# Retiming of the mixer and second-layer routing steps placed inside the expert tile loops (the two `mixing(...)` rows of `WHEN`)

A Trainium2 kernel in raw Bass, reviewed for correctness before it was run.

## The reference

~~~python
import numpy as np
import jax
import jax.numpy as jnp
def _softmax(x, axis=-1):
    return jax.nn.softmax(x, axis=axis)
def _gelu(x):
    return jax.nn.gelu(x, approximate=True)
def _silu(x):
    return jax.nn.silu(x)
def _sigmoid(x):
    return jax.nn.sigmoid(x)
def _layernorm(x, axis=-1, eps=1e-05):
    m = jnp.mean(x, axis=axis, keepdims=True)
    v = jnp.var(x, axis=axis, keepdims=True)
    return (x - m) / jnp.sqrt(v + eps)
def _scatter_add(tgt, idx, src, axis=0):
    return tgt.at[idx].add(src)
def _segment_sum(src, seg, n):
    return jax.ops.segment_sum(src, seg, n)
kernel_name = 'mk_metaformer_d2_conv_nchw512_r4_cc1b7e'
def setup_inputs(seed: int=0):
    np.random.seed(seed)
    _w = jnp.asarray
    def _rec_inputs():
        import jax
        import jax.numpy as jnp
        _gk = jax.random.key(seed)
        x = -7.109e-05 + 0.9999 * jax.random.normal(jax.random.fold_in(_gk, 1), (2, 128, 64, 64), jnp.float32)
        return x
    x = _rec_inputs()
    def _L0_conv_setup():
        import jax, jax.numpy as jnp
        import numpy as np
        B, C, H, W = (2, 128, 64, 64)
        EPS = 1e-05
        def _dwconv(x, k):
            return jax.lax.conv_general_dilated(x, k, window_strides=(1, 1), padding='VALID', dimension_numbers=('NCHW', 'OIHW', 'NCHW'), feature_group_count=x.shape[1])
        def _bn_relu(y, gamma, beta):
            m = jnp.mean(y, axis=(0, 2, 3), keepdims=True)
            v = jnp.var(y, axis=(0, 2, 3), keepdims=True)
            yn = (y - m) * jax.lax.rsqrt(v + EPS)
            return jax.nn.relu(yn * gamma.reshape(1, -1, 1, 1) + beta.reshape(1, -1, 1, 1))
        key = jax.random.key(seed)
        ks = jax.random.split(key, 11)
        inp = {'x': jax.random.normal(ks[0], (B, C, H, W), dtype=jnp.float32), 'w1': jax.random.normal(ks[1], (C, 1, H, 1), dtype=jnp.float32) * 0.05, 'w2': jax.random.normal(ks[2], (C, 1, 1, W), dtype=jnp.float32) * 0.05, 'g1': jax.random.uniform(ks[3], (C,), dtype=jnp.float32) + 0.5, 'b1': jax.random.normal(ks[4], (C,), dtype=jnp.float32) * 0.1, 'g2': jax.random.uniform(ks[5], (C,), dtype=jnp.float32) + 0.5, 'b2': jax.random.normal(ks[6], (C,), dtype=jnp.float32) * 0.1, 'lw1': jax.random.normal(ks[7], (2 * C, C), dtype=jnp.float32) * 0.02, 'lb1': jax.random.normal(ks[8], (2 * C,), dtype=jnp.float32) * 0.02, 'lw2': jax.random.normal(ks[9], (C, 2 * C), dtype=jnp.float32) * 0.02, 'lb2': jax.random.normal(ks[10], (C,), dtype=jnp.float32) * 0.02}
        return inp
    _L0_conv_all = _L0_conv_setup()
    _L0_conv_in = {k: v for k, v in _L0_conv_all.items() if k in ('w1', 'w2', 'g1', 'b1', 'g2', 'b2', 'lw1', 'lb1', 'lw2', 'lb2')}
    del _L0_conv_all
    def _L0_ffn_setup():
        import jax, jax.numpy as jnp
        import numpy as np
        TOP_K = 2
        def _moe_forward(x, Wr, br, W1, b1, W2, b2):
            leading = x.shape[:-1]
            d = x.shape[-1]
            E = Wr.shape[0]
            xf = x.reshape(-1, d)
            N = xf.shape[0]
            logits = xf @ Wr.T + br
            routing = jax.nn.softmax(logits, axis=-1)
            sel_w, sel_idx = jax.lax.top_k(routing, TOP_K)
            sel_w = sel_w / jnp.sum(sel_w, axis=-1, keepdims=True)
            combine = jnp.zeros((N, E), dtype=xf.dtype).at[jnp.arange(N)[:, None], sel_idx].add(sel_w)
            h = jax.nn.gelu(jnp.einsum('nd,edf->enf', xf, W1) + b1[:, None, :])
            y = jnp.einsum('enf,efd->end', h, W2) + b2[:, None, :]
            out = jnp.einsum('ne,end->nd', combine, y)
            return out.reshape(*leading, d)
        key = jax.random.key(seed)
        ks = jax.random.split(key, 7)
        d_model, d_ff, E = (128, 512, 8)
        B, S = (2, 512)
        std = 0.02
        return {'x': jax.random.normal(ks[0], (B, S, d_model), dtype=jnp.float32), 'Wr': jax.random.normal(ks[1], (E, d_model), dtype=jnp.float32) * std, 'br': jnp.zeros((E,), dtype=jnp.float32), 'W1': jax.random.normal(ks[2], (E, d_model, d_ff), dtype=jnp.float32) * (1.0 / np.sqrt(d_model)), 'b1': jnp.zeros((E, d_ff), dtype=jnp.float32), 'W2': jax.random.normal(ks[3], (E, d_ff, d_model), dtype=jnp.float32) * (1.0 / np.sqrt(d_ff)), 'b2': jnp.zeros((E, d_model), dtype=jnp.float32)}
    _L0_ffn_all = _L0_ffn_setup()
    _L0_ffn_in = {k: v for k, v in _L0_ffn_all.items() if k in ('Wr', 'br', 'W1', 'b1', 'W2', 'b2')}
    del _L0_ffn_all
    def _L1_conv_setup():
        import jax, jax.numpy as jnp
        import numpy as np
        KERNELS = (1, 3, 5, 7, 9, 11, 13)
        def _maxpool_same(x, k):
            if k == 1:
                return x
            return jax.lax.reduce_window(x, -jnp.inf, jax.lax.max, window_dimensions=(1, 1, k, k), window_strides=(1, 1, 1, 1), padding='SAME')
        key = jax.random.key(seed)
        k_x, k_w1, k_b1, k_w2, k_b2 = jax.random.split(key, 5)
        b, c, h, w = (8, 128, 16, 16)
        c16 = c // 16
        x = jax.random.normal(k_x, (b, c, h, w), dtype=jnp.float32)
        w1 = jax.random.normal(k_w1, (c16, c), dtype=jnp.float32) * (1.0 / np.sqrt(c))
        b1 = jax.random.normal(k_b1, (c16,), dtype=jnp.float32) * 0.1
        w2 = jax.random.normal(k_w2, (c, c16), dtype=jnp.float32) * (1.0 / np.sqrt(c16))
        b2 = jax.random.uniform(k_b2, (c,), dtype=jnp.float32, minval=0.0, maxval=6.0)
        return {'x': x, 'w1': w1, 'b1': b1, 'w2': w2, 'b2': b2}
    _L1_conv_all = _L1_conv_setup()
    _L1_conv_in = {k: v for k, v in _L1_conv_all.items() if k in ('w1', 'b1', 'w2', 'b2')}
    del _L1_conv_all
    def _L1_ffn_setup():
        import jax, jax.numpy as jnp
        import numpy as np
        TOP_K = 2
        key = jax.random.key(seed)
        ks = jax.random.split(key, 4)
        B, S, D, H, E = (2, 1024, 128, 512, 8)
        scale_in = 1.0 / np.sqrt(D)
        scale_h = 1.0 / np.sqrt(H)
        return {'x': jax.random.normal(ks[0], (B, S, D), dtype=jnp.float32), 'gate_w': jax.random.normal(ks[1], (D, E), dtype=jnp.float32) * scale_in, 'gate_b': jnp.zeros((E,), dtype=jnp.float32), 'w1': jax.random.normal(ks[2], (E, D, H), dtype=jnp.float32) * scale_in, 'b1': jnp.zeros((E, H), dtype=jnp.float32), 'w2': jax.random.normal(ks[3], (E, H, D), dtype=jnp.float32) * scale_h, 'b2': jnp.zeros((E, D), dtype=jnp.float32)}
    _L1_ffn_all = _L1_ffn_setup()
    _L1_ffn_in = {k: v for k, v in _L1_ffn_all.items() if k in ('gate_w', 'gate_b', 'w1', 'b1', 'w2', 'b2')}
    del _L1_ffn_all
    return {'x': x, 'L0_conv_w1': _L0_conv_in['w1'], 'L0_conv_w2': _L0_conv_in['w2'], 'L0_conv_g1': _L0_conv_in['g1'], 'L0_conv_b1': _L0_conv_in['b1'], 'L0_conv_g2': _L0_conv_in['g2'], 'L0_conv_b2': _L0_conv_in['b2'], 'L0_conv_lw1': _L0_conv_in['lw1'], 'L0_conv_lb1': _L0_conv_in['lb1'], 'L0_conv_lw2': _L0_conv_in['lw2'], 'L0_conv_lb2': _L0_conv_in['lb2'], 'L0_ffn_Wr': _L0_ffn_in['Wr'], 'L0_ffn_br': _L0_ffn_in['br'], 'L0_ffn_W1': _L0_ffn_in['W1'], 'L0_ffn_b1': _L0_ffn_in['b1'], 'L0_ffn_W2': _L0_ffn_in['W2'], 'L0_ffn_b2': _L0_ffn_in['b2'], 'L1_conv_w1': _L1_conv_in['w1'], 'L1_conv_b1': _L1_conv_in['b1'], 'L1_conv_w2': _L1_conv_in['w2'], 'L1_conv_b2': _L1_conv_in['b2'], 'L1_ffn_gate_w': _L1_ffn_in['gate_w'], 'L1_ffn_gate_b': _L1_ffn_in['gate_b'], 'L1_ffn_w1': _L1_ffn_in['w1'], 'L1_ffn_b1': _L1_ffn_in['b1'], 'L1_ffn_w2': _L1_ffn_in['w2'], 'L1_ffn_b2': _L1_ffn_in['b2']}
def reference(x, L0_conv_w1, L0_conv_w2, L0_conv_g1, L0_conv_b1, L0_conv_g2, L0_conv_b2, L0_conv_lw1, L0_conv_lb1, L0_conv_lw2, L0_conv_lb2, L0_ffn_Wr, L0_ffn_br, L0_ffn_W1, L0_ffn_b1, L0_ffn_W2, L0_ffn_b2, L1_conv_w1, L1_conv_b1, L1_conv_w2, L1_conv_b2, L1_ffn_gate_w, L1_ffn_gate_b, L1_ffn_w1, L1_ffn_b1, L1_ffn_w2, L1_ffn_b2):
    import jax
    import jax.numpy as jnp
    def _L0_conv_ref(x, w1, w2, g1, b1, g2, b2, lw1, lb1, lw2, lb2):
        import jax, jax.numpy as jnp
        import numpy as np
        B, C, H, W = (2, 128, 64, 64)
        EPS = 1e-05
        def _dwconv(x, k):
            return jax.lax.conv_general_dilated(x, k, window_strides=(1, 1), padding='VALID', dimension_numbers=('NCHW', 'OIHW', 'NCHW'), feature_group_count=x.shape[1])
        def _bn_relu(y, gamma, beta):
            m = jnp.mean(y, axis=(0, 2, 3), keepdims=True)
            v = jnp.var(y, axis=(0, 2, 3), keepdims=True)
            yn = (y - m) * jax.lax.rsqrt(v + EPS)
            return jax.nn.relu(yn * gamma.reshape(1, -1, 1, 1) + beta.reshape(1, -1, 1, 1))
        b, c, h, w = x.shape
        xl1 = _bn_relu(_dwconv(x, w1), g1, b1)
        xl2 = _bn_relu(_dwconv(x, w2), g2, b2)
        dot_cb = jnp.einsum('bck,bck->cb', xl1[:, :, 0, :], xl2[:, :, :, 0])
        num = dot_cb.reshape(b, c)
        num = num @ lw1.T + lb1
        num = num @ lw2.T + lb2
        num = jax.nn.softmax(num, axis=1)
        return x * num[:, :, None, None]
    def _L0_ffn_ref(x, Wr, br, W1, b1, W2, b2):
        import jax, jax.numpy as jnp
        import numpy as np
        TOP_K = 2
        def _moe_forward(x, Wr, br, W1, b1, W2, b2):
            leading = x.shape[:-1]
            d = x.shape[-1]
            E = Wr.shape[0]
            xf = x.reshape(-1, d)
            N = xf.shape[0]
            logits = xf @ Wr.T + br
            routing = jax.nn.softmax(logits, axis=-1)
            sel_w, sel_idx = jax.lax.top_k(routing, TOP_K)
            sel_w = sel_w / jnp.sum(sel_w, axis=-1, keepdims=True)
            combine = jnp.zeros((N, E), dtype=xf.dtype).at[jnp.arange(N)[:, None], sel_idx].add(sel_w)
            h = jax.nn.gelu(jnp.einsum('nd,edf->enf', xf, W1) + b1[:, None, :])
            y = jnp.einsum('enf,efd->end', h, W2) + b2[:, None, :]
            out = jnp.einsum('ne,end->nd', combine, y)
            return out.reshape(*leading, d)
        return _moe_forward(x, Wr, br, W1, b1, W2, b2)
    def _L1_conv_ref(x, w1, b1, w2, b2):
        import jax, jax.numpy as jnp
        import numpy as np
        KERNELS = (1, 3, 5, 7, 9, 11, 13)
        def _maxpool_same(x, k):
            if k == 1:
                return x
            return jax.lax.reduce_window(x, -jnp.inf, jax.lax.max, window_dimensions=(1, 1, k, k), window_strides=(1, 1, 1, 1), padding='SAME')
        b, c, h, w = x.shape
        n_k = len(KERNELS)
        gap = jnp.mean(x, axis=(2, 3))
        hmid = jax.nn.relu(jnp.einsum('bc,ec->be', gap, w1) + b1)
        score = jnp.einsum('be,ce->bc', hmid, w2) + b2
        s = jax.nn.relu(score)
        q_s = jnp.clip(jnp.floor(jax.lax.stop_gradient(s)), 0, n_k - 2).astype(jnp.int32)
        q_b = q_s + 1
        pools = jnp.stack([_maxpool_same(x, k) for k in KERNELS], axis=2)
        s_out = jnp.take_along_axis(pools, q_s[:, :, None, None, None], axis=2)[:, :, 0]
        b_out = jnp.take_along_axis(pools, q_b[:, :, None, None, None], axis=2)[:, :, 0]
        frac_b = (s - q_s.astype(s.dtype))[:, :, None, None]
        frac_s = (q_b.astype(s.dtype) - s)[:, :, None, None]
        return frac_b * b_out + frac_s * s_out + x
    def _L1_ffn_ref(x, gate_w, gate_b, w1, b1, w2, b2):
        import jax, jax.numpy as jnp
        import numpy as np
        TOP_K = 2
        B, S, D = x.shape
        E = gate_w.shape[1]
        flat_x = x.reshape(-1, D)
        gate_logits = flat_x @ gate_w + gate_b
        raw_weights = jax.nn.softmax(gate_logits, axis=-1)
        top_w, top_idx = jax.lax.top_k(raw_weights, TOP_K)
        one_hot = jax.nn.one_hot(top_idx, E, dtype=flat_x.dtype)
        gate_output = (one_hot * top_w[..., None]).sum(axis=-2)
        h = jax.nn.gelu(jnp.einsum('td,edh->teh', flat_x, w1) + b1, approximate=False)
        expert_out = jnp.einsum('teh,ehd->ted', h, w2) + b2
        combined = jnp.einsum('ted,te->td', expert_out, gate_output)
        return combined.reshape(B, S, -1)
    def _gn(v, G=32, eps=1e-05):
        B_, C_, H_, W_ = v.shape
        g = v.reshape(B_, G, C_ // G, H_, W_)
        m = jnp.mean(g, axis=(2, 3, 4), keepdims=True)
        s = jnp.var(g, axis=(2, 3, 4), keepdims=True)
        return ((g - m) / jnp.sqrt(s + eps)).reshape(v.shape)
    def _ln_c(v, eps=1e-06):
        m = jnp.mean(v, axis=1, keepdims=True)
        s = jnp.var(v, axis=1, keepdims=True)
        return (v - m) / jnp.sqrt(s + eps)
    def _ln_t(v, eps=1e-05):
        m = jnp.mean(v, axis=-1, keepdims=True)
        s = jnp.var(v, axis=-1, keepdims=True)
        return (v - m) / jnp.sqrt(s + eps)
    def _to_tokens(v):
        B_, C_, H_, W_ = v.shape
        return v.reshape(B_, C_, H_ * W_).transpose(0, 2, 1)
    def _from_tokens(t, like):
        B_, C_, H_, W_ = like.shape
        return t.transpose(0, 2, 1).reshape(B_, C_, H_, W_)
    x = x + _L0_conv_ref(_ln_c(x), L0_conv_w1, L0_conv_w2, L0_conv_g1, L0_conv_b1, L0_conv_g2, L0_conv_b2, L0_conv_lw1, L0_conv_lb1, L0_conv_lw2, L0_conv_lb2)
    t = _to_tokens(x)
    t = t + _L0_ffn_ref(_ln_t(t), L0_ffn_Wr, L0_ffn_br, L0_ffn_W1, L0_ffn_b1, L0_ffn_W2, L0_ffn_b2)
    x = _from_tokens(t, x)
    x = x + _L1_conv_ref(_ln_c(x), L1_conv_w1, L1_conv_b1, L1_conv_w2, L1_conv_b2)
    t = _to_tokens(x)
    t = t + _L1_ffn_ref(_ln_t(t), L1_ffn_gate_w, L1_ffn_gate_b, L1_ffn_w1, L1_ffn_b1, L1_ffn_w2, L1_ffn_b2)
    x = _from_tokens(t, x)
    return x
_drawn_inputs = setup_inputs
def setup_inputs(seed=0):
    import zlib
    import numpy as np
    out = dict(_drawn_inputs(seed))
    spreads = {'L0_ffn_br': (0.0, 0.1),
     'L0_ffn_b1': (0.0, 0.1),
     'L0_ffn_b2': (0.0, 0.1),
     'L1_ffn_gate_b': (0.0, 0.494),
     'L1_ffn_b1': (0.0, 0.8),
     'L1_ffn_b2': (0.0, 0.555)}
    factors = {'L0_conv_w1': 9.415,
     'L0_conv_w2': 11.219,
     'L0_conv_g1': 3.623,
     'L0_conv_b1': 5.53,
     'L0_conv_g2': 3.778,
     'L0_conv_b2': 21.026,
     'L0_conv_lb1': 64.0,
     'L0_conv_lb2': 40.974,
     'L1_conv_w1': 2.799}
    for name, (base, spread) in spreads.items():
        noise = np.random.default_rng([zlib.crc32(name.encode()), seed]).standard_normal(out[name].shape)
        drawn = base * np.exp(spread * noise) if base else spread * noise
        out[name] = jnp.asarray(drawn.astype(out[name].dtype))
    for name, factor in factors.items():
        out[name] = (out[name] * factor).astype(out[name].dtype)
    return out
~~~

## The kernel before

This version passed the check below.

Parts that the change does not touch are left out, as marked.

~~~python
from contextlib import ExitStack
import numpy as np
import concourse.bass as bass
from concourse import mybir
ALU = mybir.AluOpType
ACT = mybir.ActivationFunctionType
AX = mybir.AxisListType
F32 = mybir.dt.float32
BF16 = mybir.dt.bfloat16
I32 = mybir.dt.int32
U32 = mybir.dt.uint32
P = 128
IMAGES, SIDE = 2, 64
TOKENS = SIDE * SIDE
BLOCKS = TOKENS // P
GROUP = 4
GROUPS = BLOCKS // GROUP
EXPERTS, CHOICES, HIDDEN = 8, 2, 512
CHUNKS = HIDDEN // P
PAIRS = CHOICES * TOKENS
SLOTS = 256
HALVES = SLOTS // P
FULL = -((EXPERTS * P - PAIRS) // SLOTS)
SPLIT = -((2 * FULL - (PAIRS - EXPERTS) // P - EXPERTS) // HALVES)
TILES = FULL + SPLIT
LOADS = FULL + SPLIT * HALVES
EMPTY = 2 * PAIRS
RING = 4
W_RING = 6
QUARTERS = 4
KERNELS = 7
BANDS = 3
SHARED = SIDE * 3 // 4
UNITS = 4
HALF = BLOCKS // 2
BIAS = 2 * HIDDEN
EXPERT = BIAS + CHUNKS + 1
FIRST = 7 * P + 6
LATER = 3 * EXPERTS + 1
ROWS = 4 * P + 1
W_AHEAD = 4
G_AHEAD = 4
RUNS = [(0, 1), (2, 3)]
AFTER_UP, AFTER_DOWN = 0.3, 0.6
def mixing(b, read, state, norm, route, slots, rows, invert):
    u = 2 + b
    steps = [(read, "outputs", b, 0, 1, 2, 3)]
    steps += [(state[q], "mix_state", b, q) for q in range(QUARTERS)]
    steps += [(norm, "mix_norm", b, *range(QUARTERS)), (norm, "mix_score", b), (norm + AFTER_UP, "mix_score_out", b)]
    for half in range(2):
        steps += [(route[half], "route_turn", u, half), (route[half], "route_products", u, half)]
    steps += [(slots, "route_slots", u), (slots, "route_exp", u)]
    steps += [(rows[q], "route_rows", u, q) for q in range(QUARTERS)]
    steps += [(invert[i], "route_invert", u, *divmod(i, 2)) for i in range(2 * CHOICES)]
    return steps + [(rows[-1], "route_store", u)]
WHEN = [
    [(4, "route_turn", 1, 0), (6, "route_turn", 1, 1), (8, "route_products", 1, 0), (10, "route_products", 1, 1),
     (13, "route_exp", 1), (13.3, "route_slots", 1), (20, "route_invert", 1, 0, 0), (21, "route_invert", 1, 0, 1),
     (23, "route_invert", 1, 1, 0), (24, "route_invert", 1, 1, 1), (26, "route_store", 1)],
    mixing(0, read=3, state=(6, 7, 7.6, 8), norm=11, route=(28.6, 29.3), slots=32, rows=(31, 32.6, 33, 34),
           invert=(35.6, 36.6, 37, 38)),
    mixing(1, read=0, state=(2, 2.6, 3, 4), norm=5, route=(23.6, 24.3), slots=26.6, rows=(26, 27, 27.6, 28),
           invert=(29, 30, 30.6, 31)),
    [(8, "outputs", 2, 0), (10, "outputs", 2, 1), (12, "outputs", 2, 2), (14, "outputs", 2, 3),
     (24, "last_store", 0), (TILES + 2, "outputs", 3, *range(GROUPS)), (TILES + 2, "last_store", 1)],
]
class Count:
    def __init__(self, sem, eng):
        self.sem, self.eng, self.n = sem, eng, 0
    def step(self, ins=None):
        self.n += 1
        if ins is not None:
            ins.then_inc(self.sem, 1)
    def wait(self, back=0):
        self.eng.wait_ge(self.sem, self.n - back)
class Tile:
    def __init__(self, unit, j):
        self.s = unit * TILES + j
        run = next(r for r in RUNS if unit in r)
        self.first, self.last = run[0] * TILES, (run[-1] + 1) * TILES - 1
    def at(self, d=0):
        return divmod(self.s + d, TILES)
    def has(self, d=0):
        return self.first <= self.s + d <= self.last
    def old(self, d):
        return self.s + d >= 0
    def done(self, d=0, per=1, part=None):
        return (self.s + d) * per + (per if part is None else part)
    def slot(self, n, d=0):
        return (self.s + d) % n
    def landed(self, d=0, each=1):
        return ((self.s + d) // RING + 1) * 16 * each
    def parts(self, d=0):
        return HALVES if self.at(d)[1] >= FULL else 1
    def load(self, h=0, d=0):
        unit, at = self.at(d)
        return unit * LOADS + (at if at < FULL else FULL + HALVES * (at - FULL) + h)
def columns(t, d=0):
    n = t.parts(d)
    return [(h, slice(h * SLOTS // n, (h + 1) * SLOTS // n)) for h in range(n)]
def tile_of_load(n):
    unit, i = divmod(n, LOADS)
    return unit * TILES + (i if i < FULL else FULL + (i - FULL) // HALVES)
def tile_steps(unit, step, between):
    extra = 2 * ends_run(unit)
    def insert(at):
        if round(at, 1) in between:
            between[round(at, 1)]()
    for j in range(TILES + extra):
        insert(j)
        step(Tile(unit, j), lambda part, j=j: insert(j + part))
    if extra:
        insert(TILES + extra)
def begins_run(u):
    return any(u == r[0] for r in RUNS)
def ends_run(u):
    return any(u == r[-1] for r in RUNS)
def plan(u, **work):
    found = {}
    for at, name, *args in WHEN[u]:
        if name in work:
            at = round(at, 1)
            before = found.get(at)
            found[at] = (lambda before=before, f=work[name], args=args: (before and before(), f(*args)))
    return found
def build(nc, x, x_tokens, experts, first, later, rows, out):
    with ExitStack() as ctx:
        def sb(name, shape, dt=F32):
            return ctx.enter_context(nc.sbuf_tensor(name, shape, dt))
        def ps(name, shape, dt=F32):
            return ctx.enter_context(nc.psum_tensor(name, shape, dt))
        def sem(name):
            return ctx.enter_context(nc.semaphore(name))
        xn_rows = [nc.dram_tensor(f"xn_rows{u}", [TOKENS, P], F32).ap() for u in range(UNITS)]
        y_rows = [nc.dram_tensor(f"y_rows{u}", [PAIRS, P], F32).ap() for u in range(UNITS)]
        state = [sb(f"state{b}", [P, TOKENS]) for b in range(IMAGES)]
        tok = [sb(f"tok{b}", [P, BLOCKS, P]) for b in range(IMAGES)]
        work = [sb(f"work{i}", [P, TOKENS]) for i in range(3)]
        tok_flat = [t[:].rearrange("p t c -> p (t c)") for t in tok]
        work_tok = [w[:].rearrange("p (t c) -> p t c", t=BLOCKS) for w in work]
        ident = sb("ident", [P, P])
        ones = sb("ones", [P, P], BF16)
        before = sb("before", [P, P], BF16)
        lane = sb("lane", [P, P, GROUP], BF16)
        block_no = sb("block_no", [P, TILES * HALVES, GROUP], BF16)
        seat_no = sb("seat_no", [P, LOADS])
        unit_step = sb("unit_step", [P, 2 * EXPERTS])
        rank_no = sb("rank_no", [P, EXPERTS])
        resets = sb("resets", [P, EXPERTS, BLOCKS])
        row_hi = sb("row_hi", [P, CHOICES])
        row_lo = sb("row_lo", [P, BLOCKS], BF16)
        step_no = sb("step_no", [P, KERNELS])
        par = sb("par", [P, LATER])
        par_e = sb("par_e", [EXPERTS, ROWS])
        router_b = par[:, 0:2 * EXPERTS].rearrange("p (l e) -> p l e", l=2)
        mix_w1T = par[:, 2 * EXPERTS:3 * EXPERTS]
        mix_b2 = par[:, 3 * EXPERTS:LATER]
        router = par_e[:, 0:2 * P].rearrange("e (l c) -> e l c", l=2)
        mix_w2T = par_e[:, 2 * P:3 * P]
        mix_b1 = par_e[:, 3 * P:3 * P + 1]
        gate_b2 = par_e[0:1, 3 * P + 1:ROWS]
        router_sum = sb("router_sum", [EXPERTS, 2])
        routerT = sb("routerT", [P, 2, EXPERTS])
        stats = sb("stats", [P, BLOCKS, 6])
        mean = sb("mean", [P, BLOCKS])
        rstd = sb("rstd", [P, BLOCKS])
        var = sb("var", [P, BLOCKS])
        shift = sb("shift", [P, BLOCKS])
        tmp_s = sb("tmp_s", [P, BLOCKS])
        line_mul = sb("line_mul", [P, 2])
        line_add = sb("line_add", [P, 2])
        dots = sb("dots", [P, IMAGES])
        gate = sb("gate", [P, IMAGES])
        half_no = sb("half_no", [P, IMAGES])
        dots_in = sb("dots_in", [P, IMAGES, IMAGES])
        soft = sb("soft", [IMAGES, 2, P])
        soft_s = sb("soft_s", [IMAGES, 4])
        hid = sb("hid", [P, 2, IMAGES])
        z = sb("z", [P, BLOCKS, EXPERTS])
        za = sb("za", [P, BLOCKS, EXPERTS])
        zb = sb("zb", [P, BLOCKS, EXPERTS])
        prob = sb("prob", [P, BLOCKS, EXPERTS])
        top = sb("top", [P, 4, BLOCKS])
        chosen = sb("chosen", [P, CHOICES, EXPERTS, BLOCKS])
        chosen_any = sb("chosen_any", [P, EXPERTS, BLOCKS], BF16)
        share = [sb(f"share{b}", [P, CHOICES, BLOCKS]) for b in range(IMAGES)]
        prefix = sb("prefix", [P, EXPERTS, BLOCKS])
        upto = sb("upto", [P, EXPERTS, BLOCKS])
        total = sb("total", [P, EXPERTS, BLOCKS])
        seats = sb("seats", [P, 3, 2 * EXPERTS])
        seat_thr = sb("seat_thr", [P, 2, EXPERTS])
        n_tiles_i = sb("n_tiles_i", [P, EXPERTS], I32)
        place = sb("place", [P, CHOICES, BLOCKS])
        place_i = sb("place_i", [P, 3, CHOICES, BLOCKS], I32)
        shared = sb("shared", [P, P * BLOCKS // 2])
        lw1 = shared[:, 0:4 * P].rearrange("p (k j) -> p k j", k=IMAGES)
        lw2T = shared[:, 4 * P:6 * P].rearrange("p (a c) -> p a c", a=2)
        conv_w = shared[:, 6 * P:7 * P].rearrange("p (k s) -> p k s", k=2)
        gamma, beta, lb1 = [shared[:, 7 * P + 2 * i:7 * P + 2 * i + 2] for i in range(3)]
        lines = shared[:, 12 * P:14 * P].rearrange("p (k b s) -> p k b s", k=2, b=IMAGES)
        hot_blocks = sb("hot_blocks", [P, TILES * HALVES * BLOCKS])
        first_stats = hot_blocks[:, 0:12 * BLOCKS].rearrange("p (t s) -> p t s", s=6)
        first_mean, first_var, first_tmp, first_rstd, first_shift = [
            hot_blocks[:, (12 + 2 * i) * BLOCKS:(14 + 2 * i) * BLOCKS] for i in range(5)]
        place_b = sb("place_b", [P, 2, CHOICES, BLOCKS], BF16)
        tile_e = sb("tile_e", [P, 2, LOADS])
        rows_f = sb("rows_f", [P, 2, TILES * HALVES])
        tile_expert = [sb(f"tile_expert{i}", [P, LOADS], I32) for i in range(2)]
        tile_rows = [sb(f"tile_rows{i}", [P, TILES, 2, HALVES], U32) for i in range(2)]
        gap_parts = sb("gap_parts", [P, GROUPS])
        gap = sb("gap", [P, 1])
        mix_h = sb("mix_h", [EXPERTS, 1])
        mix_s = sb("mix_s", [P, 4])
        mix_hot = sb("mix_hot", [P, 3, KERNELS])
        xg = sb("xg", [P, RING, HALVES, P])
        xT = sb("xT", [P, 2, SLOTS])
        expert = sb("expert", [P, W_RING, EXPERT])
        hT = sb("hT", [P, 2, CHUNKS, SLOTS])
        yT = sb("yT", [P, 2, SLOTS])
        yr = sb("yr", [P, RING, HALVES, P])
        def one_hots(u, k):
            lanes = shared if k == 0 else hT if u == 0 else work[1]
            blocks = hot_blocks if k == 0 else work[2]
            if lanes is hT:
                lanes = hT[:].rearrange("p a c s -> p (a c s)")
            return (lanes[:, 0:P * BLOCKS // 2].bitcast(BF16).rearrange("p (g q t) -> p g q t", g=GROUPS, t=GROUP),
                    blocks[:, 0:TILES * HALVES * BLOCKS].bitcast(BF16)
                    .rearrange("p (g a q t) -> p g a q t", a=2, g=GROUPS, t=GROUP))
        xT_ps = ps("xT_ps", [P, 512])
        h_ps = [ps(f"h_ps{i}", [P, 2, SLOTS]) for i in range(2)]
        yT_ps = ps("yT_ps", [P, 512])
        yr_ps = ps("yr_ps", [P, 4, P])
        turn_ps = ps("turn_ps", [P, 2, 512])
        acc_ps = ps("acc_ps", [P, 512])
        s_par = sem("params_loaded")
        s_first = sem("gate_parameters_loaded")
        s_x = [sem(f"image{b}_loaded") for b in range(IMAGES)]
        s_x_tok = [[sem(f"image{b}_tokens{q}_loaded") for q in range(QUARTERS)] for b in range(IMAGES)]
        s_const = sem("constants_made")
        s_own = sem("vector_steps")
        s_turned = sem("turn_bank_filled")
        s_freed = [sem(f"turn_bank{i}_freed") for i in range(2)]
        s_acc = sem("acc_bank_filled")
        s_acc_free = sem("acc_bank_freed")
        s_ready = sem("vector_result_for_tensor")
        s_ln_odd = sem("odd_group_normalised_by_scalar")
        s_ln = sem("normalised_group_for_tensor")
        s_state = sem("state_for_tensor")
        s_exp_in = sem("exp_input_ready")
        s_exp = sem("exp_done")
        s_stats = sem("token_statistics_ready")
        s_mul = sem("product_with_column_weights_made")
        s_sum = sem("product_with_column_weights_summed")
        s_xn = sem("normalised_rows_ready")
        s_xn_st = [sem(f"normalised_rows_stored{u}") for u in range(UNITS)]
        s_experts = sem("tile_experts_ready")
        s_rows = sem("tile_rows_ready")
        s_hot = sem("one_hots_ready")
        s_hot_used = sem("one_hots_used")
        s_gath = [sem(f"gathered{i}") for i in range(RING)]
        s_w = [sem(f"weights_loaded{i}") for i in range(W_RING)]
        s_xt_ps = sem("x_turned")
        s_xt_sb = sem("x_turned_copied")
# ... lines 264 to 275 left out
        PARAMETERS = 2
        IDENT, CONSTS = 2, 18
        BANKS = (1 + 2 * GROUPS + 3) + UNITS * (GROUPS + 2) + IMAGES * (2 * GROUPS + 2)
# ... lines 279 to 293 left out
        def _(sp):
# ... lines 295 to 336 left out
            sp.dma_start(par[:], later).then_inc(s_par, 16)
            sp.dma_start(par_e[:], rows).then_inc(s_par, 16)
            for b in range(IMAGES):
                for q in range(QUARTERS):
                    sp.dma_start(tok[b][:, quarter(q), :], x_tokens[b][:, quarter(q), :]).then_inc(s_x_tok[b][q], 16)
            sp.dma_start(shared[:, 0:FIRST], first).then_inc(s_first, 16)
            for b in range(IMAGES):
                sp.dma_start(state[b][:], x[b].rearrange("c h w -> c (h w)")).then_inc(s_x[b], 16)
            store_normalised(0)
            for u in range(UNITS):
# ... lines 347 to 410 left out
        def _(act):
# ... lines 412 to 479 left out
            def mix_state(b, *parts):
                to_channels(state[b], *parts)
            def mix_norm(b, *parts):
                to_channels(work[1], *parts, sums=gap_parts)
# ... lines 484 to 535 left out
        def _(pe):
# ... lines 537 to 548 left out
            def channel(b):
                return lambda t: state[b][:, t * P:(t + 1) * P]
            def route_turn(u, *parts):
                for part in parts:
# ... lines 553 to 710 left out
        def _(dve):
# ... lines 712 to 714 left out
            def op(ins):
                own.step(ins)
                own.wait()
            def read():
                bank = turned.n % 2
                turned.step()
# ... lines 721 to 765 left out
            def parameters():
# ... lines 767 to 770 left out
                dve.tensor_scalar(router[:, 1, :], router[:, 1, :], router_sum[:, 1:2], None, ALU.add).then_inc(s_ready, 1)
                bank = read()
                dve.tensor_copy(routerT[:].rearrange("p l e -> p (l e)"), bank[:, 0:2 * EXPERTS]).then_inc(s_freed[(turned.n - 1) % 2], 1)
            parameters()
# ... lines 775 to 818 left out
            dve.tensor_tensor(dots_in[:], bc(dots[:].unsqueeze(2), by_half), bc(half_no[:].unsqueeze(1), by_half), ALU.mult) \
                .then_inc(s_ready, 1)
            bank = read()
            op(dve.tensor_tensor(hid[:], bank[:, 0:2 * IMAGES].rearrange("p (a b) -> p a b", a=2),
                                 bc(lb1.unsqueeze(2), [P, 2, IMAGES]), ALU.add))
            dve.sem_inc(s_ready, 1)
            dve.sem_inc(s_freed[(turned.n - 1) % 2], 1)
            bank = read()
            op(dve.tensor_reduce(soft_s[:, 0:1], bank[0:IMAGES, 0:P], AX.X, ALU.max))
            dve.tensor_scalar(soft_s[:, 1:2], soft_s[:, 0:1], -1.0, None, ALU.mult).then_inc(s_exp_in, 1)
# ... lines 829 to 832 left out
            dve.sem_inc(s_ready, 1)
            bank = read()
            op(dve.tensor_copy(gate[:], bank[:, 0:IMAGES]))
            dve.sem_inc(s_freed[(turned.n - 1) % 2], 1)
# ... lines 837 to 839 left out
            def add_gated(b):
                dve.wait_ge(s_x[b], 16)
                for half in halves():
                    dve.scalar_tensor_tensor(state[b][:, half], work[b][:, half], gate[:, b:b + 1],
                                             state[b][:, half], ALU.mult, ALU.add).then_inc(s_state, 1)
            def one_hot(k):
                op(dve.tensor_reduce(top[:, 1, :], zb[:], AX.X, ALU.max))
                op(dve.tensor_tensor(chosen[:, k, :, :].rearrange("p e t -> p t e"), zb[:],
                                     bc(top[:, 1, :].unsqueeze(2), [P, BLOCKS, EXPERTS]), ALU.is_equal))
            def route(u):
                layer, b = divmod(u, IMAGES)
                hot = u % 2
# ... lines 852 to 874 left out
                dve.tensor_tensor(chosen_any[:], chosen[:, 0, :, :], chosen[:, 1, :, :], ALU.add).then_inc(s_ready, 1)
                bank = read()
                op(dve.tensor_copy(prefix[:].rearrange("p e t -> p (e t)"), bank[:, 0:EXPERTS * BLOCKS]))
                dve.sem_inc(s_freed[(turned.n - 1) % 2], 1)
                bank = read()
                op(dve.tensor_copy(total[:].rearrange("p e t -> p (e t)"), bank[:, 0:EXPERTS * BLOCKS]))
                dve.sem_inc(s_freed[(turned.n - 1) % 2], 1)
# ... lines 882 to 992 left out
            def mix(b):
# ... lines 994 to 1013 left out
                def grow_down(low=0, high=SIDE, n=BANDS):
                    for r in bands(max(low, 1), min(high, last), n):
                        ins = dve.tensor_tensor(pool_in[:, r, :], across[:, r.start - 1:r.stop - 1, :],
                                                across[:, r.start + 1:r.stop + 1, :], ALU.max)
                    rows = slice(0 if low == 0 else last, SIDE if high == SIDE else 1, last)
                    inner = slice(1 if low == 0 else edge, last if high == SIDE else 2, edge - 1)
                    op(dve.tensor_copy(pool_in[:, rows, :], across[:, inner, :]))
                def with_centre(to):
                    for r in bands(0, SIDE):
                        ins = dve.tensor_tensor(to[:, r, :], across[:, r, :], pool_in[:, r, :], ALU.max)
                    op(ins)
                def add_weighted(k, low=0, high=SIDE, n=BANDS):
                    for r in bands(low, high, n):
                        part = slice(r.start * SIDE, r.stop * SIDE)
                        ins = dve.scalar_tensor_tensor(state[b][:, part], work[1][:, part], mix_hot[:, 0, k:k + 1],
                                                       state[b][:, part], ALU.mult, ALU.add)
                    return ins
                bank = read()
                op(dve.tensor_scalar(mix_h[:], bank[0:EXPERTS, 0:1], mix_b1, 0.0, ALU.add, ALU.max))
                dve.sem_inc(s_freed[(turned.n - 1) % 2], 1)
                dve.sem_inc(s_ready, 1)
                grow_across()
                bank = read()
                op(dve.tensor_scalar(mix_s[:, 0:1], bank[:, 0:1], mix_b2, 0.0, ALU.add, ALU.max))
                dve.sem_inc(s_freed[(turned.n - 1) % 2], 1)
# ... lines 1039 to 1062 left out
            for b in range(IMAGES):
                add_gated(b)
                route(b)
            dve.sem_inc(s_buf, 1)
            for b in range(IMAGES):
                combine(b)
                mix(b)
                route(2 + b)
            for b in range(IMAGES):
                combine(2 + b)
                if b == 0:
                    dve.sem_inc(s_buf, 1)
LAYERS = [("L0_ffn_W1", "L0_ffn_b1", "L0_ffn_W2", "L0_ffn_b2"), ("L1_ffn_w1", "L1_ffn_b1", "L1_ffn_w2", "L1_ffn_b2")]
def laid_out(inputs):
# ... lines 1077 to 1088 left out
    later = np.concatenate([np.tile(a["L0_ffn_br"][None], (P, 1)), np.tile(a["L1_ffn_gate_b"][None], (P, 1)),
                            a["L1_conv_w1"].T, a["L1_conv_b2"][:, None]], axis=1)
    rows = np.concatenate([a["L0_ffn_Wr"], a["L1_ffn_gate_w"].T, a["L1_conv_w2"].T, a["L1_conv_b1"][:, None],
                           np.tile(a["L0_conv_lb2"][None], (EXPERTS, 1))], axis=1)
    x_tokens = a["x"].reshape(IMAGES, P, BLOCKS, P).transpose(0, 3, 2, 1)
    return dict(x=a["x"], x_tokens=x_tokens, experts=experts, first=first, later=later, rows=rows)
def kernel(**inputs):
    import concourse.bacc as bacc
# ... lines 1097 to 1099 left out
    for name, a in laid_out(inputs).items():
        a = np.ascontiguousarray(a)
        arrays[f"in_{name}"] = a
        args[name] = nc.dram_tensor(f"in_{name}", a.shape, mybir.dt.from_np(a.dtype), kind="ExternalInput").ap()
    out = nc.dram_tensor("out_0", (IMAGES, P, BLOCKS, P), F32, kind="ExternalOutput").ap()
# ... lines 1105 to 1109 left out
~~~

## The change

The change moves the side work of the second layer to new places in the expert tile loops of units 1 and 2. Routing for unit 2 starts at tile 28 and its inversions now end at 34.3 instead of 38, so that the side work is over before the run drains. For unit 3 the output read and the mixing steps start slightly later, and the routing steps are packed between tiles 25 and 31.3. Only the times change; the work, its buffers and its order inside each image are meant to stay as they were.

~~~diff
--- before.py
+++ after.py
@@ -56,12 +56,12 @@
 WHEN = [
     [(4, "route_turn", 1, 0), (6, "route_turn", 1, 1), (8, "route_products", 1, 0), (10, "route_products", 1, 1),
      (13, "route_exp", 1), (13.3, "route_slots", 1), (20, "route_invert", 1, 0, 0), (21, "route_invert", 1, 0, 1),
      (23, "route_invert", 1, 1, 0), (24, "route_invert", 1, 1, 1), (26, "route_store", 1)],
-    mixing(0, read=3, state=(6, 7, 7.6, 8), norm=11, route=(28.6, 29.3), slots=32, rows=(31, 32.6, 33, 34),
-           invert=(35.6, 36.6, 37, 38)),
-    mixing(1, read=0, state=(2, 2.6, 3, 4), norm=5, route=(23.6, 24.3), slots=26.6, rows=(26, 27, 27.6, 28),
-           invert=(29, 30, 30.6, 31)),
+    mixing(0, read=3, state=(6, 7, 7.6, 8), norm=11, route=(28, 28.3), slots=30.3, rows=(30, 31, 31.6, 32.6),
+           invert=(33, 33.3, 34, 34.3)),
+    mixing(1, read=2, state=(4, 5, 5.6, 6), norm=7, route=(25, 25.6), slots=28, rows=(27.3, 28.6, 29.3, 30),
+           invert=(30.3, 30.6, 31, 31.3)),
     [(8, "outputs", 2, 0), (10, "outputs", 2, 1), (12, "outputs", 2, 2), (14, "outputs", 2, 3),
      (24, "last_store", 0), (TILES + 2, "outputs", 3, *range(GROUPS)), (TILES + 2, "last_store", 1)],
 ]
 class Count:
~~~

## The check

The check is the build for the chip, then a run in the instruction-level simulator with its race detector on. The run must end, and the outputs must be finite and agree with the reference within bounds. The ways it can end:

A. it passes
B. a data race: two accesses to the same memory (SBUF, PSUM or DRAM) that nothing orders, a PSUM bank conflict among them
C. a semaphore race: a wait that different increments can meet, or an increment or clear that is not ordered with a wait and can change what the wait sees
D. deadlock or hang: instructions wait on each other for ever, whether the build finds the cycle, the simulator stops, or the run times out
E. NaN or inf turns up in an output or on the way
F. wrong values: finite, but they differ from the reference by more than the check allows
G. a read of memory that was never written or still holds another tile's data, or an access out of bounds
H. the build refuses the kernel: no space, an operand or instruction that the hardware rules do not allow, or a check of the builder such as low-precision accumulation
I. the chip stops the program with an error

## The review, before the run

No arithmetic, shape, dtype or buffer changes. What changes is where each engine emits its side steps, so the risks are a step that is never emitted, a cyclic wait, or lost ordering.

**Constants.** FULL = 28, SPLIT = 8, TILES = 36 and LOADS = 44. Unit 2 has steps 0 to 35. Unit 1 ends a run and has steps 0 to 37, plus `insert(38)`. Every new time is at most 34.3, so none falls past the loop.

**Keys.** All new times end in .0, .3 or .6, matching `AFTER_UP, AFTER_DOWN = 0.3, 0.6`. Both sides use `round(at, 1)`, so float error is harmless. `plan` chains functions that share a key.

**Order within a unit.**
- Unit 2 runs state 6..8, norm 11, score 11.3, turn and products 28 and 28.3, rows[0] 30, slots 30.3, other rows 31..32.6, inversions 33..34.3.
- Unit 3 runs 4..6, 7, 7.3, 25 and 25.6, 27.3, 28, 28.6..30, 30.3..31.3.
- rows[0] < slots < rows[1] < rows[3] < first inversion held before and still holds. The sequence over the two `turn_ps` banks, with vector code using `bank = turned.n % 2`, therefore does not change.

**Reused memory.** `work[1]` and `work[2]` hold the one-hots for k = 1. Unit 2's inversions still come before `outputs` of unit 1, now read at unit 2 step 2 instead of 0. `tile_rows[u % 2]` is rewritten by `route(2)` only after `combine(0)`, which needs unit 0's outputs. No new race is visible.

**Prefetch into unit 3.** With G_AHEAD = 4, unit 3's first gather falls at unit 2 step 32. The last inversion is at 31.3 and the store at 30. By step 31 the tensor engine needs only tiles fetched several steps earlier, so this adds waiting but no evident cycle.

**Tensor and scalar engines at the fractions.**
- `route_turn` already ran at 28.6, 29.3, 23.6 and 24.3. The tensor engine therefore calls both fractions.
- The visible `route` code has no `read()` for the eight turned groups, so the scalar engine probably drains them at the same points.
- `route_exp` and `route_slots` together at 30.3 are new, as are rows at 27.3 and 29.3. They look sound if that inference holds.

**Least trusted place: `return steps + [(rows[-1], "route_store", u)]`.**
- The store takes its time from the last rows entry. For unit 2 that moves from 34 to 32.6.
- The sync engine issues `store_normalised(0)` and then enters `for u in range(UNITS)`, so it very likely owns `route_store`, `outputs` and `last_store`.
- Before this change every such step had a whole-number time: 26, 34 and 28 for the stores; 3, 0, 8, 10, 12, 14 and 38 for the reads; 24 and 38 for the last stores. The passing version never exercised a fraction there.
- `tile_steps` calls `insert(j)` itself, but a fraction fires only if the engine's own step calls its callback: `lambda part, j=j: insert(j + part)`.
- A step that only loads expert weights has no up or down stage and little reason to call it. Nothing checks that every plan entry was used.
- If the callback is not called, `plan` holds a key 32.6 that no one looks up. `xn_rows2` is then never stored and `s_xn_st[2]` stays at 0. Unit 2's gathers would wait on it for ever, with tensor, scalar and vector work stalling behind them.
- The Trainium skill's "Debugging Trainium Hangs" lists an unsatisfiable semaphore wait as a first cause of a hang.
- Unit 3's store at 30 is whole and safe. No visible line closes the 32.6 case, because the sync step body is left out.

**Numerics and build.** Operands are identical, so wrong values or a build refusal are unlikely. If the gather did not wait for the store, the failure would be a read of unwritten DRAM instead. The name `normalised_rows_stored` argues for a wait.

Chances: A 39%, B 4%, C 2%, D 49%, E 1%, F 2%, G 2%, H 1%, I 0%.

Forecast: D

## The result

The version deadlocked.

~~~text
DeadlockException: Deadlock detected!
simulate(): machine quiescent with 17 timeline(s) still parked — deadlock:
  core 0 I-10323: parked on SemWait { wait: SyncWait { sync_type: semaphore, id: 137, ant_name: Some("gathered0"), wait_mode: sem_ge_imm, wait_value: Some(608), wait_reg: None }, receive_overhead_ns: 12 }
  core 0 I-13811: parked on SemWait { wait: SyncWait { sync_type: semaphore, id: 131, ant_name: Some("normalised_rows_stored2"), wait_mode: sem_ge_imm, wait_value: Some(64), wait_reg: None }, receive_overhead_ns: 7 }
  core 0 I-13813: parked on DeviceAcquire { device: Engine { engine: DVE, component: WAIT_STAGE }, role: OTHER, parts: DeviceParts { mask: 65535, mode: 0 } }
  core 0 I-13815: parked on DeviceAcquire { device: Engine { engine: DVE, component: WAIT_STAGE }, role: OTHER, parts: DeviceParts { mask: 65535, mode: 0 } }
  core 0 I-13817: parked on DeviceAcquire { device: Engine { engine: DVE, component: WAIT_STAGE }, role: OTHER, parts: DeviceParts { mask: 65535, mode: 0 } }
  core 0 I-13819: parked on DeviceAcquire { device: Engine { engine: DVE, component: WAIT_STAGE }, role: OTHER, parts: DeviceParts { mask: 65535, mode: 0 } }
  core 0 I-13821: parked on DeviceAcquire { device: Engine { engine: DVE, component: WAIT_STAGE }, role: OTHER, parts: DeviceParts { mask: 65535, mode: 0 } }
  core 0 I-13823: parked on DeviceAcquire { device: Engine { engine: DVE, component: WAIT_STAGE }, role: OTHER, parts: DeviceParts { mask: 65535, mode: 0 } }
  core 0 I-13825: parked on DeviceAcquire { device: Engine { engine: DVE, component: WAIT_STAGE }, role: OTHER, parts: DeviceParts { mask: 65535, mode: 0 } }
  core 0 I-13827: parked on DeviceAcquire { device: Engine { engine: DVE, component: WAIT_STAGE }, role: OTHER, parts: DeviceParts { mask: 65535, mode: 0 } }
  core 0 I-13835: parked on DeviceAcquire { device: Engine { engine: DVE, component: ISSUE_QUEUE }, role: OTHER, parts: DeviceParts { mask: 65535, mode: 0 } }
  core 0 I-1528: parked on SemWait { wait: SyncWait { sync_type: semaphore, id: 152, ant_name: Some("expert_out_copied"), wait_mode: sem_ge_imm, wait_value: Some(73), wait_reg: None }, receive_overhead_ns: 0 }
  core 0 I-4022: parked on SemWait { wait: SyncWait { sync_type: semaphore, id: 131, ant_name: Some("normalised_rows_stored2"), wait_mode: sem_ge_imm, wait_value: Some(64), wait_reg: None }, receive_overhead_ns: 8 }
  core 0 I-6477: parked on SemWait { wait: SyncWait { sync_type: semaphore, id: 147, ant_name: Some("x_turned"), wait_mode: sem_ge_imm, wait_v
~~~

## The repair

A later version passed the same check. Against the failing version:

~~~diff
--- before.py
+++ after.py
@@ -51,19 +51,19 @@
         steps += [(route[half], "route_turn", u, half), (route[half], "route_products", u, half)]
     steps += [(slots, "route_slots", u), (slots, "route_exp", u)]
     steps += [(rows[q], "route_rows", u, q) for q in range(QUARTERS)]
     steps += [(invert[i], "route_invert", u, *divmod(i, 2)) for i in range(2 * CHOICES)]
     return steps + [(rows[-1], "route_store", u)]
 WHEN = [
     [(4, "route_turn", 1, 0), (6, "route_turn", 1, 1), (8, "route_products", 1, 0), (10, "route_products", 1, 1),
      (13, "route_exp", 1), (13.3, "route_slots", 1), (20, "route_invert", 1, 0, 0), (21, "route_invert", 1, 0, 1),
      (23, "route_invert", 1, 1, 0), (24, "route_invert", 1, 1, 1), (26, "route_store", 1)],
-    mixing(0, read=3, state=(6, 7, 7.6, 8), norm=11, route=(28, 28.3), slots=30.3, rows=(30, 31, 31.6, 32.6),
+    mixing(0, read=3, state=(6, 7, 7.6, 8), norm=11, route=(28, 28.3), slots=30.3, rows=(30, 31, 31.6, 33),
            invert=(33, 33.3, 34, 34.3)),
     mixing(1, read=2, state=(4, 5, 5.6, 6), norm=7, route=(25, 25.6), slots=28, rows=(27.3, 28.6, 29.3, 30),
            invert=(30.3, 30.6, 31, 31.3)),
     [(8, "outputs", 2, 0), (10, "outputs", 2, 1), (12, "outputs", 2, 2), (14, "outputs", 2, 3),
      (24, "last_store", 0), (TILES + 2, "outputs", 3, *range(GROUPS)), (TILES + 2, "last_store", 1)],
 ]
 class Count:
     def __init__(self, sem, eng):
         self.sem, self.eng, self.n = sem, eng, 0
~~~

## Why

**Lines at fault.** The cause lies in two lines together. `mixing` ends with `return steps + [(rows[-1], "route_store", u)]`, so the store of the normalised rows takes its time from the last entry of `rows`. The change set that entry to 32.6 with `rows=(30, 31, 31.6, 32.6)`. Before, it was 34.

This row is the second entry of `WHEN`, so it runs inside unit 1's tile loop. With `u = 2 + b` and b = 0 it prepares unit 2.

**How a step is emitted.** `tile_steps` calls `insert(j)` itself for every whole j. A fractional key is reached only through the callback `lambda part, j=j: insert(j + part)`, and only if the engine's own step calls it with that part. Nothing in the printed code checks that every key of `plan` was used. A key nobody asks for disappears without an error from `tile_steps`, and its work is never written into the program.

**What isolates the store.** The passing version already had 32.6 in this same row, as `rows=(31, 32.6, 33, 34)`. There `route_rows` ran at 32.6, so the engines that do `route_rows` answer that key. The step new to a fraction is `route_store`. In the passing version all its times were whole: 26, 34 and 28.

**The message.** Two instructions are parked on `normalised_rows_stored2` at 64, which is four DMA completions of 16. The counts place the stop.
- TILES is 36, so unit 2's tile 0 has s = 72 and ring slot 0.
- `landed` gives (72 // 4 + 1) * 16 * each = 304 * each. The parked `gathered0` wait is for 608, so each = 2. With each = 1, 608 would need s = 148, beyond the last tile 143.
- `expert_out_copied` at 73 is `done` for s = 72 with one count per tile.

So the machine stops at unit 2's first tile. In code order the store belongs in unit 1's loop, before any gather of unit 2. By the names, the gather waits for the store and the tensor work waits for the gather on `gathered0`; by its count the wait on `expert_out_copied` lies further down the same tile, while the count of the wait on `x_turned` is cut off. By its number, I-13811 is the vector queue's wait on the same store semaphore, with later vector instructions queued behind it.

No visible entry shows the store itself waiting on one of these steps. The best reading is that the increment is missing from the program, not that there is a cycle. I-1528, parked for s = 72, supports this if it belongs to the sync engine. That engine's body is the first one printed and I-1528 is the lowest number shown. It would then already have passed unit 1's loop without the store.

**The repair.** One number changes: the last `rows` entry goes from 32.6 to 33. `route_rows` for quarter 3 and `route_store` move together to key 33, which `tile_steps` inserts unconditionally. The store is emitted again and the waits are met. All the other new times passed unchanged, including fractional `route_rows`, `route_turn`, `route_slots` and `route_invert`, so none of them causes the fault by itself.

This cures the instance and silences nothing. The trap stays: another fractional last `rows` entry would lose the store again. A check at the end of `tile_steps` that every key of `between` was called would expose it at build time (not run).

**What is not settled.** The sync engine's step is among the lines left out, so the missing callback is inferred. The message does not print the semaphore's value. It is cut off, with 14 of 17 parked entries visible, so a store issued but stuck is not strictly excluded. Moving the row step and the store together also does not separate them formally. The old 32.6 entry does that.

## On a chip

A chip would hang as well, because waits on an increment that the program never contains cannot be met; the Trainium skill's "Debugging Trainium Hangs" counts unsatisfiable semaphore waits among the usual causes of a hang. This rests on that page and on the inference that the store was never emitted; no chip run is shown.

## The review in hindsight

The review was right, in letter and, as far as the evidence shows, in cause. The deciding step was to follow `rows[-1]` into `route_store`, list the times of the steps it gave to the sync engine, and conclude "The passing version never exercised a fraction there." It then read `tile_steps` closely enough to see that a fraction fires only through the callback, and it predicted the wait on `s_xn_st[2]`.

One argument was missing. The old row held 32.6 as its second `rows` entry, so `route_rows` was already known to answer that key in the same unit. That would have narrowed the doubt at that key to the store alone. A smaller flaw is the labelling: "Unit 2 runs state 6..8" names steps that stand in unit 1's loop, which makes the placement harder to follow.

## What to carry to other kernels

When work is scheduled by a table of times that several engines look up, check for each engine which times its own loop really asks for, and compare them with the times that engine's steps used in a passing version. A time derived from another entry, such as `rows[-1]`, moves a step that the change does not name. A lookup that drops unused entries can turn a bad time into a missing DMA and then into a semaphore wait that nothing can meet.
